# Rework of the kernel's two tails: sharing the last state-times-C multiply, reordering the last routing work, and summing the two expert results on the tensor engine into PSUM

A Trainium2 kernel in raw Bass, reviewed for correctness before it was run.

## The reference

~~~python
import numpy as np
import jax
import jax.numpy as jnp
def _softmax(x, axis=-1):
    return jax.nn.softmax(x, axis=axis)
def _gelu(x):
    return jax.nn.gelu(x, approximate=True)
def _silu(x):
    return jax.nn.silu(x)
def _sigmoid(x):
    return jax.nn.sigmoid(x)
def _layernorm(x, axis=-1, eps=1e-05):
    m = jnp.mean(x, axis=axis, keepdims=True)
    v = jnp.var(x, axis=axis, keepdims=True)
    return (x - m) / jnp.sqrt(v + eps)
def _scatter_add(tgt, idx, src, axis=0):
    return tgt.at[idx].add(src)
def _segment_sum(src, seg, n):
    return jax.ops.segment_sum(src, seg, n)
kernel_name = 'mk_seq_postln_d1_jaxref_r8_66d5f3'
def setup_inputs(seed: int=0):
    np.random.seed(seed)
    _w = jnp.asarray
    def _L0_attn_setup():
        import jax, jax.numpy as jnp
        import numpy as np
        D_MODEL = 128
        D_INNER = 256
        D_STATE = 16
        D_CONV = 4
        DT_RANK = 64
        B_SZ = 2
        L_SEQ = 256
        EPS = 1e-06
        def _silu(v):
            return v * jax.nn.sigmoid(v)
        key = jax.random.key(seed)
        ks = jax.random.split(key, 9)
        def g(k, shape, scale=0.02):
            return jax.random.normal(k, shape, jnp.float32) * scale
        return {'x': jax.random.normal(ks[0], (B_SZ, L_SEQ, D_MODEL), jnp.float32), 'ln_gamma': jnp.ones((D_MODEL,), jnp.float32), 'ln_beta': jnp.zeros((D_MODEL,), jnp.float32), 'in_proj_w': g(ks[1], (2 * D_INNER, D_MODEL)), 'conv_w': g(ks[2], (D_INNER, 1, D_CONV), 0.1), 'conv_b': g(ks[3], (D_INNER,), 0.1), 'x_proj_w': g(ks[4], (DT_RANK + 2 * D_STATE, D_INNER)), 'dt_proj_w': g(ks[5], (D_INNER, DT_RANK), 0.1), 'dt_proj_b': g(ks[6], (D_INNER,), 0.1), 'A_log': jnp.log(jnp.broadcast_to(jnp.arange(1, D_STATE + 1, dtype=jnp.float32), (D_INNER, D_STATE))), 'D': jnp.ones((D_INNER,), jnp.float32), 'out_proj_w': g(ks[7], (D_MODEL, D_INNER))}
    _L0_attn_in = _L0_attn_setup()
    def _L0_ffn_setup():
        import jax, jax.numpy as jnp
        import numpy as np
        D = 128
        H = 512
        E = 8
        K = 2
        B, S = (4, 256)
        key = jax.random.key(seed)
        ks = jax.random.split(key, 8)
        def lin(k, fan_in, shape):
            bound = 1.0 / np.sqrt(fan_in)
            return jax.random.uniform(k, shape, jnp.float32, -bound, bound)
        return {'x': jax.random.normal(ks[0], (B, S, D), jnp.float32), 'Wg': lin(ks[1], D, (D, E)), 'bg': lin(ks[2], D, (E,)), 'W1': lin(ks[3], D, (E, D, H)), 'b1': lin(ks[4], D, (E, H)), 'W2': lin(ks[5], H, (E, H, D)), 'b2': lin(ks[6], H, (E, D))}
    _L0_ffn_in = _L0_ffn_setup()
    _d = {'L0_attn_x': _L0_attn_in['x'], 'L0_attn_ln_gamma': _L0_attn_in['ln_gamma'], 'L0_attn_ln_beta': _L0_attn_in['ln_beta'], 'L0_attn_in_proj_w': _L0_attn_in['in_proj_w'], 'L0_attn_conv_w': _L0_attn_in['conv_w'], 'L0_attn_conv_b': _L0_attn_in['conv_b'], 'L0_attn_x_proj_w': _L0_attn_in['x_proj_w'], 'L0_attn_dt_proj_w': _L0_attn_in['dt_proj_w'], 'L0_attn_dt_proj_b': _L0_attn_in['dt_proj_b'], 'L0_attn_A_log': _L0_attn_in['A_log'], 'L0_attn_D': _L0_attn_in['D'], 'L0_attn_out_proj_w': _L0_attn_in['out_proj_w'], 'L0_ffn_Wg': _L0_ffn_in['Wg'], 'L0_ffn_bg': _L0_ffn_in['bg'], 'L0_ffn_W1': _L0_ffn_in['W1'], 'L0_ffn_b1': _L0_ffn_in['b1'], 'L0_ffn_W2': _L0_ffn_in['W2'], 'L0_ffn_b2': _L0_ffn_in['b2']}
    _x0 = _d['L0_attn_x']
    _d['L0_attn_x'] = jax.random.normal(jax.random.fold_in(jax.random.key(seed), 1), (2, 2048, 128), dtype=_x0.dtype)
    del _x0
    return _d
def reference(L0_attn_x, L0_attn_ln_gamma, L0_attn_ln_beta, L0_attn_in_proj_w, L0_attn_conv_w, L0_attn_conv_b, L0_attn_x_proj_w, L0_attn_dt_proj_w, L0_attn_dt_proj_b, L0_attn_A_log, L0_attn_D, L0_attn_out_proj_w, L0_ffn_Wg, L0_ffn_bg, L0_ffn_W1, L0_ffn_b1, L0_ffn_W2, L0_ffn_b2):
    def _L0_attn_ref(x, ln_gamma, ln_beta, in_proj_w, conv_w, conv_b, x_proj_w, dt_proj_w, dt_proj_b, A_log, D, out_proj_w):
        import jax, jax.numpy as jnp
        import numpy as np
        D_MODEL = 128
        D_INNER = 256
        D_STATE = 16
        D_CONV = 4
        DT_RANK = 64
        B_SZ = 2
        L_SEQ = 256
        EPS = 1e-06
        def _silu(v):
            return v * jax.nn.sigmoid(v)
        B, L, _ = x.shape
        mu = x.mean(-1, keepdims=True)
        var = x.var(-1, keepdims=True)
        h = (x - mu) / jnp.sqrt(var + EPS) * ln_gamma + ln_beta
        xz = jnp.einsum('bld,ed->bel', h, in_proj_w)
        u, z = jnp.split(xz, 2, axis=1)
        up = jnp.pad(u, ((0, 0), (0, 0), (D_CONV - 1, 0)))
        uc = jax.lax.conv_general_dilated(up, conv_w, (1,), 'VALID', dimension_numbers=('NCH', 'OIH', 'NCH'), feature_group_count=D_INNER)
        uc = _silu(uc + conv_b[None, :, None])
        x_dbl = jnp.einsum('bdl,ed->ble', uc, x_proj_w)
        dt, Bm, Cm = jnp.split(x_dbl, [DT_RANK, DT_RANK + D_STATE], axis=-1)
        delta = jnp.einsum('blr,dr->bdl', dt, dt_proj_w) + dt_proj_b[None, :, None]
        delta = jax.nn.softplus(delta)
        A = -jnp.exp(A_log)
        deltaA = jnp.exp(jnp.einsum('bdl,dn->bdln', delta, A))
        Bm = jnp.transpose(Bm, (0, 2, 1))
        Cm = jnp.transpose(Cm, (0, 2, 1))
        deltaB_u = jnp.einsum('bdl,bnl,bdl->bdln', delta, Bm, uc)
        def step(state, inp):
            dA, dBu, Ct = inp
            state = dA * state + dBu
            y = jnp.einsum('bdn,bn->bd', state, Ct)
            return (state, y)
        init = jnp.zeros((B, D_INNER, D_STATE), jnp.float32)
        _, ys = jax.lax.scan(step, init, (jnp.moveaxis(deltaA, 2, 0), jnp.moveaxis(deltaB_u, 2, 0), jnp.moveaxis(Cm, 2, 0)))
        y = jnp.moveaxis(ys, 0, 2)
        y = y + uc * D[None, :, None]
        y = y * _silu(z)
        out = jnp.einsum('bdl,ed->ble', y, out_proj_w)
        return out + x
    def _L0_ffn_ref(x, Wg, bg, W1, b1, W2, b2):
        import jax, jax.numpy as jnp
        import numpy as np
        D = 128
        H = 512
        E = 8
        K = 2
        B, S = (4, 256)
        B_, S_, D_ = x.shape
        xt = x.reshape(-1, D_)
        logits = xt @ Wg + bg
        scores = jax.nn.softmax(logits, axis=-1)
        topk_probs, topk_idx = jax.lax.top_k(scores, K)
        h = jnp.einsum('nd,edh->enh', xt, W1) + b1[:, None, :]
        h = jax.nn.gelu(h, approximate=False)
        eo = jnp.einsum('enh,ehd->end', h, W2) + b2[:, None, :]
        eo = jnp.transpose(eo, (1, 0, 2))
        sel = jnp.take_along_axis(eo, topk_idx[:, :, None], axis=1)
        out = jnp.einsum('nk,nkd->nd', topk_probs, sel)
        return out.reshape(B_, S_, D_)
    x = L0_attn_x
    x = _layernorm(x + _L0_attn_ref(x, L0_attn_ln_gamma, L0_attn_ln_beta, L0_attn_in_proj_w, L0_attn_conv_w, L0_attn_conv_b, L0_attn_x_proj_w, L0_attn_dt_proj_w, L0_attn_dt_proj_b, L0_attn_A_log, L0_attn_D, L0_attn_out_proj_w), axis=-1)
    x = _layernorm(x + _L0_ffn_ref(x, L0_ffn_Wg, L0_ffn_bg, L0_ffn_W1, L0_ffn_b1, L0_ffn_W2, L0_ffn_b2), axis=-1)
    return x
_drawn_inputs = setup_inputs
def setup_inputs(seed=0):
    import zlib
    import numpy as np
    out = dict(_drawn_inputs(seed))
    spreads = {'L0_attn_ln_gamma': (1.0, 0.6), 'L0_attn_ln_beta': (0.0, 0.8), 'L0_attn_D': (1.0, 0.6)}
    factors = {'L0_attn_in_proj_w': 8.0,
     'L0_attn_conv_w': 8.0,
     'L0_attn_conv_b': 8.0,
     'L0_attn_x_proj_w': 8.0,
     'L0_attn_dt_proj_w': 8.0,
     'L0_attn_dt_proj_b': 8.0,
     'L0_attn_A_log': 8.0,
     'L0_attn_out_proj_w': 8.0,
     'L0_ffn_bg': 4.295,
     'L0_ffn_b1': 8.0,
     'L0_ffn_b2': 6.759}
    for name, (base, spread) in spreads.items():
        noise = np.random.default_rng([zlib.crc32(name.encode()), seed]).standard_normal(out[name].shape)
        drawn = base * np.exp(spread * noise) if base else spread * noise
        out[name] = jnp.asarray(drawn.astype(out[name].dtype))
    for name, factor in factors.items():
        out[name] = (out[name] * factor).astype(out[name].dtype)
    return out
~~~

## The kernel before

This version passed the check below.

Parts that the change does not touch are left out, as marked.

~~~python
from contextlib import ExitStack
import concourse.bass as bass
from concourse import mybir
ALU = mybir.AluOpType
ACT = mybir.ActivationFunctionType
BF16 = mybir.dt.bfloat16
F32 = mybir.dt.float32
U32 = mybir.dt.uint32
AX_X = mybir.AxisListType.X
P = 128
B, L, D = 2, 2048, 128
DI, N, RANK, TAPS = 256, 16, 64, 4
E, H = 8, 512
T = 512
UNITS = B * L // T
TT = T // P
HALVES = DI // P
CH = P // N
ORDER = (0, 2, 1, 3)
QUADS = 8
STEPS = 4 * QUADS
HK = H // P
XP = RANK + 2 * N
NTOK = B * L
MAXT = 2 * NTOK // P + E - 1
ROOM = NTOK // P
REGION = ROOM + 1
ROWS = 2 * NTOK + 2 * E * P
WIDE = 132
K_PARTS = {"base": E, "thresholds": ROOM, "numbers": MAXT, "lane": E, "one8": E, "idc": TT, "spare": 2 * E, "fold": 4 * 32}
K_AT = {}
CONSTS = 0
# ... lines 33 to 49 left out
FILLS = fill_order()
KEPT_BUSY = {3: (4, "dt1", 1), 15: (3, "out", -1), 19: (6, "u1", 2), 23: (3, "z0", 2), 26: (4, "xn", -1), 28: (4, "xn", -1)}
DRAINED_BY_DVE = {(w, u) for w in ("logits", "ranks") for u in range(UNITS)} | {("out", UNITS - 1)} | {("T", 1), ("u0", 1), ("dt0", 0), ("dt1", 0)}
# ... lines 53 to 57 left out
def mamba_moe(nc, consts, bcsel, du_d, xs, results, x, ln_gamma, ln_beta, in_proj_w, conv_w, conv_b, x_proj_w,
              dt_proj_w, dt_proj_b, A_log, Dskip, out_proj_w, Wg, bg, W1, b1, W2, b2, out):
    with ExitStack() as ctx:
        def sb(name, shape, dt=F32):
            return ctx.enter_context(nc.sbuf_tensor(name, shape, dt))
        def sem(name):
            return ctx.enter_context(nc.semaphore(name))
# ... lines 65 to 188 left out
        is_second = sb("is_second", [P, 8])
        is_first = sb("is_first", [P, 8])
        prob = sb("prob", [P, 8])
        tail = sb("tail", [P, E], U32)
        fillb = sb("fillb", [P, E, WIDE])
        fills = sb("fills", [P, E, WIDE])
        ycomb = [hs[:, a, 2 * r:2 * r + 2, :].rearrange("p k (t d) -> p k t d", t=TT) for a in range(2) for r in range(2)]
        ycomb += [pre[:, 2 * r:2 * r + 2, :].rearrange("p k (t d) -> p k t d", t=TT) for r in range(2)]
        ycomb += [room[:].rearrange("p k (t d) -> p k t d", t=TT) for room in (relu, rest)]
        total = [hc[:, 0, r, :].rearrange("p (t d) -> p t d", t=TT) for r in range(4)]
        final = [hc[:, 1, r, :].rearrange("p (t d) -> p t d", t=TT) for r in range(4)]
        fst = [sb(f"fst{r}", [P, TT, 6]) for r in range(2)]
        fmv = [sb(f"fmv{r}", [P, TT, 2]) for r in range(4)]
        fveps = [sb(f"fveps{r}", [P, TT]) for r in range(4)]
        fnmean = [sb(f"fnmean{r}", [P, TT]) for r in range(4)]
        frstd = [sb(f"frstd{r}", [P, TT]) for r in range(4)]
        fnmr = [sb(f"fnmr{r}", [P, TT]) for r in range(4)]
        bank = [ctx.enter_context(nc.psum_tensor(f"bank{i}", [P, 512], F32)) for i in range(8)]
        dbank, Brep, ybank, fbank = bank[0:4], bank[4], bank[5], bank[6:8]
        first_b = square[:].rearrange("p t d -> p (t d)")
        first_du_bank = (bank[5], bank[6], bank[7], bank[5])
        xT_bank, h_bank, o_bank = bank[0:2], bank[2:4], bank[5:7]
        s_w = sem("weights_loaded")
        s_wt = sem("in_proj_and_conv_weights_loaded")
        s_wb = sem("conv_and_dt_biases_loaded")
        s_wx = sem("norm_and_projection_weights_loaded")
        s_w2 = sem("gate_weights_and_constants_loaded")
        s_w3 = sem("expert_weights_loaded")
        s_k = sem("pool_constants")
        s_al = sem("alog_permuted")
        s_tap = sem("taps_scaled")
# ... lines 220 to 256 left out
        s_dul0 = sem("first_du_spread_by_tile")
        s_fb = sem("first_B_copied")
        s_dr = sem("delta_pairs_spread")
        s_ex = sem("decay_done")
        s_bu0 = sem("first_inflow_done_by_tile")
        s_bu = sem("inflow_done")
        s_sc = sem("scan_done")
        s_st = sem("state_kept")
        s_hc = sem("hc_done")
        s_y = sem("y_added")
        s_yd = sem("y_gated")
        s_cst = sem("ln1_stats")
        s_cag = sem("ln1_aggr")
        s_tw = sem("two_on_the_diagonal")
        s_wc = sem("output_weights_centred")
        s_tm = sem("twice_minus_mean")
        s_sq = sem("ln1_squares")
        s_crs = sem("ln1_rstd")
        s_xn = sem("xn_done")
        s_top = sem("top_found")
        s_ti = sem("top_indexed")
        s_exs = sem("ex_shifted")
        s_oh = sem("one_hots")
        s_tk = sem("taken_done")
        s_gex = sem("gate_exp")
# ... lines 282 to 315 left out
        def drained(eng, f):
            by_dve, n = drains_up_to(f)
            eng.wait_ge(s_fv if by_dve else s_fd, n)
        block = ctx.enter_context(nc.Block())
        @block.sync
        def _(sp):
# ... lines 322 to 355 left out
            for dst, src in ((gam, ln_gamma), (bet, ln_beta)):
                sp.dma_start(dst[:], src.unsqueeze(1)).then_inc(s_wx, 16)
            sp.dma_start(wxp_raw, x_proj_w).then_inc(s_wx, 16)
            sp.dma_start(wdt_raw, dt_proj_w.rearrange("(h p) r -> p h r", p=P)).then_inc(s_wx, 16)
# ... lines 360 to 428 left out
            def load_sum(u):
                for k in range(2):
                    sp.dma_start(ycomb[u][:, k], results[bass.ds(NTOK * k + T * u, T), :]
                                 .rearrange("(p t) d -> p t d", p=P)).then_inc(c_in[u], 16)
            def store(u):
                sp.wait_ge(s_fin, u + 1)
                sp.dma_start(out[u % 2, bass.ds(u // 2 * T, T), :].rearrange("(p t) d -> p t d", p=P),
                             final[u % 4]).then_inc(s_out[u % 4], 16)
            for r in range(8):
                sp.wait_ge(e_sc[r], 16 * ((MAXT + 7 - r) // 8))
            sp.wait_ge(s_hc, 2 * QUADS * UNITS)
            sp.wait_ge(s_y, QUADS * UNITS)
            for u in range(UNITS):
                load_sum(u)
            for u in range(UNITS):
                store(u)
            for r in range(4):
                sp.wait_ge(s_out[r], 16 * (UNITS // 4))
        @block.gpsimd
        def _(pool):
            chain = [0]
            def link(ins):
                chain[0] += 1
                ins.then_inc(s_k, 1)
                pool.wait_ge(s_k, chain[0])
            link(nc.gpsimd.memset(ident[:], 0.0))
            link(nc.gpsimd.affine_select(out=ident[:], in_=ident[:], compare_op=ALU.not_equal, fill=1.0, base=0,
                                         pattern=[[-1, P]], channel_multiplier=1))
            link(nc.gpsimd.memset(minus_half[:], -0.5))
            def rsqrt(ve, rs, nm, product, moments, eps, done, u):
                nc.gpsimd.tensor_scalar(ve[:], moments[:, :, 1], eps, None, ALU.add).then_inc(done, 1)
                nc.gpsimd.tensor_scalar(nm[:], moments[:, :, 0], -1.0, None, ALU.mult).then_inc(done, 1)
                pool.wait_ge(done, 4 * u + 2)
# ... lines 462 to 473 left out
            def relu_plus_exp(u):
                pool.wait_ge(s_e, u + 2)
                drained(pool, fill_of(u, "dt1"))
                nc.gpsimd.tensor_tensor(relu[:], relu[:], rest[:], ALU.add).then_inc(s_rl, 1)
            def first_relu_plus_exp():
                for h in range(HALVES):
# ... lines 480 to 482 left out
                ins.then_inc(s_rl, 1)
            def times_c(Q, pair):
                u, q = Q // QUADS, Q % QUADS
                pool.wait_ge(s_sc, 4 * Q + 2 * pair + 2)
                after(pool, s_y, Q - 1)
                if q == 0 and pair == 0:
                    drained(pool, fill_of(u, "c"))
                two = slice(pair, 4, 2)
                nc.gpsimd.tensor_tensor(hc[:, Q % 2, two, :], hs[:, Q % 2, two, :],
                                        Crep[u % 3][:].unsqueeze(1).broadcast_to([P, 2, T]), ALU.mult).then_inc(s_hc, 1)
            def back_spread(u):
                pool.wait_ge(s_sq, u + 1)
                after(pool, s_xn, u)
                nc.gpsimd.tensor_scalar(cveps[:], squares[:], 1.0 / D, 1e-5, ALU.mult, ALU.add).then_inc(s_crs, 2)
                pool.wait_ge(s_crs, 4 * u + 2)
                nc.gpsimd.tensor_tensor(crstd[:], cveps[:], minus_half[:], ALU.pow).then_inc(s_crs, 1)
# ... lines 499 to 501 left out
            def add_log(u):
                pool.wait_ge(s_lin, u - 1)
                nc.gpsimd.tensor_tensor(delta[u % 2][:], delta[u % 2][:], minus_w[:], ALU.add).then_inc(s_bend, 1)
            def less_negative(u):
                pool.wait_ge(s_neg, u)
# ... lines 507 to 522 left out
            def name_rows(u):
                pool.wait_ge(s_xn, u + 1)
                pool.wait_ge(s_ti, u + 1)
                row = xn[u % 2]
                nc.gpsimd.tensor_scalar(row[:, :, D], idc, float(T * u), None, ALU.add).then_inc(s_row, 1)
                nc.gpsimd.tensor_copy(row[:, :, D + 1], topi[:, :, 0]).then_inc(s_row, 1)
            def weigh_rows(u):
# ... lines 530 to 534 left out
                nc.gpsimd.tensor_tensor(row[:, :, D + 3], second[:], row[:, :, D + 2], ALU.subtract).then_inc(s_row, 1)
            def list_rows(u, n):
                if n == 0:
                    pool.wait_ge(s_po, u + 1)
                    pool.wait_ge(s_row, 5 * u + 5)
                    nc.gpsimd.tensor_tensor(carrier[:, u:u + 1], one8[:, 0:1], one8[:, 0:1], ALU.mult)
                nc.gpsimd.indirect_dma_start(
                    out=xs, out_offset=bass.IndirectOffsetOnAxis(ap=pos[u % 2][:, n:n + 1], axis=0),
                    in_=xn[u % 2][:, n % TT, :], in_offset=None).then_inc(s_scat[u % 2], 16)
            def host(j):
                late = j + 1 < UNITS
                for slot in range(2 * QUADS):
                    times_c(QUADS * j + slot // 2, slot % 2)
                    if slot == 12 and j + 3 < UNITS:
                        front_rstd(j + 3)
                    if j == 0 and slot == 1:
                        front_rstd(2)
                    if slot == 7 and late and j >= 1:
                        add_log(j + 1)
                    if slot == 7 and j >= 1:
                        back_spread(j - 1)
                    if slot == 9 and late:
                        less_negative(j + 1)
                    if slot == 10 and late:
                        delta_u(j + 1)
                    if slot == (5 if j else 7) and late:
                        relu_plus_exp(j + 1)
                    if j >= 2:
                        if slot == 1:
                            shift_ex(j - 2)
                        if slot == 3:
                            mask_ranks(j - 2)
                        if slot == 6:
                            places(j - 2)
                            name_rows(j - 2)
                            weigh_rows(j - 2)
                        listing = (11, 12, 13, 14) if late else (8, 9, 10, 11)
                        if slot in listing:
                            first_row = 2 * listing.index(slot)
                            list_rows(j - 2, first_row)
                            list_rows(j - 2, first_row + 1)
            front_rstd(0)
            front_rstd(1)
            pool.wait_ge(s_zero, 8)
            for p in range(4):
                rows = sel[32 * p:32 * p + 32, p % 2, :, :].rearrange("r m (n c) -> r m n c", c=CH)
# ... lines 581 to 588 left out
            link(nc.gpsimd.memset(fillb[:], 0.0))
            nc.gpsimd.tensor_tensor(twice[:], ident[:], ident[:], ALU.add).then_inc(s_tw, 1)
            pool.wait_ge(s_w2, 64)
            nc.gpsimd.tensor_copy(fills[:, :, D], spare[:, 0:E]).then_inc(s_idle, 1)
            nc.gpsimd.tensor_copy(fills[:, :, D + 1], lane).then_inc(s_idle, 1)
            nc.gpsimd.tensor_copy(fillb[:, :, D], spare[:, E:2 * E]).then_inc(s_idle, 1)
            nc.gpsimd.tensor_copy(fillb[:, :, D + 1], lane[:, E - 1:E].broadcast_to([P, E])).then_inc(s_idle, 1)
            first_relu_plus_exp()
            for j in range(UNITS):
                host(j)
            last = UNITS - 1
            shift_ex(last - 1)
            name_rows(last - 1)
            mask_ranks(last - 1)
            places(last - 1)
            weigh_rows(last - 1)
            for n in range(TT):
                list_rows(last - 1, n)
            back_rstd(last)
            for n in range(TT, 2 * TT):
                list_rows(last - 1, n)
            shift_ex(last)
            name_rows(last)
            mask_ranks(last)
            places(last)
            weigh_rows(last)
            for n in range(2 * TT):
                list_rows(last, n)
            def scatter(n):
                pool.wait_ge(e_id, n + 1)
                pool.wait_ge(e_ob, n + 1)
                nc.gpsimd.tensor_tensor(carrier[:, UNITS + n:UNITS + n + 1], one8[:, 0:1], one8[:, 0:1], ALU.mult)
# ... lines 621 to 625 left out
            for u in range(UNITS):
                pool.wait_ge(s_fe2, 2 * u + 2)
                after(pool, s_fin, u - 3)
                nc.gpsimd.tensor_tensor(frstd[u % 4][:], fveps[u % 4][:], minus_half[:], ALU.pow).then_inc(s_fr2, 1)
                pool.wait_ge(s_fr2, 2 * u + 1)
                nc.gpsimd.tensor_tensor(fnmr[u % 4][:], fnmean[u % 4][:], frstd[u % 4][:], ALU.mult).then_inc(s_fr2, 1)
        @block.tensor
        def _(pe):
# ... lines 634 to 682 left out
            def late_weights():
# ... lines 684 to 687 left out
                nc.tensor.transpose(bank[3][:, 0:32], alog_nc, ident[0:32, 0:32])
                nc.tensor.transpose(bank[3][:, 32:64], b1_raw, ident[0:32, 0:32]).then_inc(s_pT, 1)
            def first_z(h):
                pe.wait_ge(s_pe, 3)
# ... lines 692 to 717 left out
            def spread_pair(R):
# ... lines 719 to 724 left out
                if r in (0, 8):
                    pe.wait_ge(s_dl, 2 * u + (1 if r == 0 else 2))
                after(pe, s_sc, 2 * R - 2)
                q, odd = r // 2, r % 2
# ... lines 729 to 736 left out
                if k == 1:
                    drained(pe, fill_of(0, "c"))
                if k == 2:
                    drained(pe, fill_of(1, "T"))
                if k == 3:
                    pe.wait_ge(s_bu0, 1)
                nc.tensor.matmul(first_du_bank[k][:], sel[rows, odd, 0, :], du[rows, 0, :]).then_inc(s_dul0, 1)
            def add_states(Q):
                u, q = Q // QUADS, Q % QUADS
                pe.wait_ge(s_hc, 2 * Q + 2)
                if q % 4 == 0:
                    after(pe, s_yd, 2 * u + q // 4)
                for j in range(4):
                    ins = nc.tensor.matmul(ybank[32 * j:32 * j + 32, :], fold[:, q % 4, :], hc[:, Q % 2, j, :],
                                           start=(q % 4 == 0), stop=(q % 4 == 3))
                ins.then_inc(s_y, 1)
            def add_skip(u, h):
                nc.tensor.matmul(ybank[:], skip[:, h, :], uc[u % 3][:, h, :], start=False, stop=False)
            def out_proj(u, ts):
                mbank = fbank[fill_of(u, "out") % 2]
                if 0 in ts:
                    front_bank(u, "out")
# ... lines 759 to 786 left out
            def ranks(u):
# ... lines 788 to 795 left out
                ins.then_inc(s_ff, 1)
            def idle_tail(times):
                for _ in range(times):
                    nc.tensor.matmul(dbank[3][:], ones[:], idle_rhs[:])
# ... lines 800 to 907 left out
            pe.wait_ge(s_w2, 64)
            spread_b(0)
            spread_c(0)
            xhat_T(1)
            idle(14)
            for j in range(UNITS):
                host(j)
            last = UNITS - 1
            add_states(QUADS * UNITS - 2)
            add_states(QUADS * UNITS - 1)
            ranks(last - 1)
            idle_tail(5)
            out_proj(last, (0, 1, 2, 3))
            idle_tail(30)
            xn_T(last)
            logits(last)
            ranks(last)
            idle_tail(64)
            def x_T(n):
                pe.wait_ge(e_g[n % 8], 16 * (n // 8 + 1))
                after(pe, e_xe, n - 1)
                nc.tensor.transpose(xT_bank[n % 2][:, 0:P], xg[:, n % 8, 0:D], ident[:]).then_inc(e_xT, 1)
            def hidden(n):
                pe.wait_ge(e_xe, n + 1)
                pe.wait_ge(e_w[n % 4], 16 * (n // 4 + 1))
                after(pe, e_ge, n - 1)
                for k in range(HK):
# ... lines 935 to 947 left out
            chosen = {}
            for n in range(MAXT + 2):
                if n < MAXT:
                    chosen[n] = index(etab[0:1, n:n + 1], mybir.EngineType.PE, E - 1)
                    x_T(n)
                if 1 <= n <= MAXT:
                    hidden(n - 1)
                if n >= 2:
                    output(n - 2, chosen[n - 2])
        @block.scalar
        def _(act):
            def filled(u, what):
                f = fill_of(u, what)
                act.wait_ge(s_ff, f + 1)
                return fbank[f % 2]
            def xhats(u, ts=range(TT)):
                act.wait_ge(s_frs, 4 * u + 4)
                after(act, s_ff, fill_of(u - 1, "T") + 1 if u else 0)
                for t in ts:
                    ins = nc.scalar.activation(xhat[:, t, :], xin[u % 4][:, t, :], ACT.Identity, bias=nmr[:, t:t + 1],
                                               scale=rstd[:, t:t + 1])
                if TT - 1 in ts:
                    ins.then_inc(s_xh, 1)
            def h_evac(u):
                o = filled(u, "T")
                if u >= 2:
                    nc.scalar.copy(hT[u % 2][:, 0:TAPS - 1], hT[u % 2][:, T:]).then_inc(s_carry, 1)
                    act.wait_ge(s_carry, u - 1)
                nc.scalar.activation(hT[u % 2][:, TAPS - 1:], o[:], ACT.Identity, bias=bet[:], scale=gam[:]).then_inc(s_fd, 1)
            def u_evac(u, h):
                o = filled(u, ("u0", "u1")[h])
                if u == 2:
                    drained(act, fill_of(1, "u0"))
                nc.scalar.activation(pre[:, 2 * h, :], o[:], ACT.Identity, bias=cb[:, h:h + 1]).then_inc(s_fd, 1)
            def z_evac(u, h):
                o = filled(u, ("z0", "z1")[h])
# ... lines 984 to 1006 left out
            def c_evac(u):
                o = filled(u, "c")
                after(act, s_hc, 2 * QUADS * (u - 2))
                nc.scalar.copy(Crep[u % 3][:], o[:]).then_inc(s_fd, 1)
            def abs_relu(u, h):
                if h == 0:
# ... lines 1013 to 1057 left out
            def keep(Q):
                act.wait_ge(s_sc, 4 * Q + 4)
                nc.scalar.copy(state[:, Q // QUADS % 2, Q % QUADS, :], hs[:, Q % 2, :, T - 1]).then_inc(s_st, 1)
            def residual(u):
                after(act, s_xn, u)
# ... lines 1063 to 1132 left out
                        if g == 24:
                            z_evac(j + 2, 1)
                        if g == 26:
                            silus(j + 2)
                        if g == 31:
                            xdbl_evac(j + 2)
            def first_host(g):
                if g == 3:
                    u_evac(1, 1)
                if g == 5:
                    z_evac(1, 0)
                    z_evac(1, 1)
                    silus(1)
                if g == 8:
                    xhats(2)
                if g == 10:
                    xdbl_evac(1)
                if g == 11:
                    abs_relu(1, 0)
# ... lines 1152 to 1211 left out
                                               bias=b1T[:, bass.ds(e * HK + k, 1)])
                ins.then_inc(e_ge, 1)
            act.wait_ge(s_plan, 14)
            for n in range(MAXT):
                gelu(n, index(etab[0:1, n:n + 1], mybir.EngineType.Activation, E - 1))
            for u in range(UNITS):
                act.wait_ge(s_fr2, 2 * u + 2)
                after(act, s_out[u % 4], 16 * (u // 4))
                for t in range(TT):
                    ins = nc.scalar.activation(final[u % 4][:, t, :], total[u % 4][:, t, :], ACT.Identity,
                                               bias=fnmr[u % 4][:, t:t + 1], scale=frstd[u % 4][:, t:t + 1])
                ins.then_inc(s_fin, 1)
        @block.vector
        def _(dve):
            nc.vector.memset(idle_rhs[:], 1.0).then_inc(s_zero, 1)
            nc.vector.memset(ones[:], 1.0).then_inc(s_zero, 1)
            nc.vector.memset(state[:], 0.0).then_inc(s_zero, 1)
            for b in range(B):
                nc.vector.memset(hT[b][:, 0:TAPS - 1], 0.0).then_inc(s_zero, 1)
            def moments(st, src, mvar, s1, s2, u):
                for t in range(TT):
                    ins = nc.vector.bn_stats(st[:, t, :], src[:, t, :])
                ins.then_inc(s1, 1)
                dve.wait_ge(s1, u + 1)
# ... lines 1236 to 1250 left out
            for h in range(HALVES):
                dve.wait_ge(s_pT, h + 1)
                nc.vector.tensor_copy(wtapT[:, h].rearrange("p k c -> p (k c)"), bank[h][:]).then_inc(s_pe, 1)
            dve.wait_ge(s_pT, 3)
            nc.vector.tensor_copy(wzT[:].rearrange("p h c -> p (h c)"), bank[2][:, 0:256]).then_inc(s_pe, 1)
            nc.vector.tensor_copy(wxpT[:].rearrange("p h c -> p (h c)"), bank[3][:, 0:2 * XP]).then_inc(s_pe, 1)
            nc.vector.tensor_copy(wdtT[0:RANK].rearrange("p h c -> p (h c)"), bank[3][0:RANK, 256:512]).then_inc(s_pe, 1)
            nc.vector.memset(sel[:], 0.0).then_inc(s_zero, 1)
            front_stats(1)
# ... lines 1260 to 1265 left out
            dve.wait_ge(s_pT, 4)
            nc.vector.tensor_copy(woutT[:].rearrange("p h c -> p (h c)"), bank[2][:, 0:256]).then_inc(s_pe, 1)
            nc.vector.tensor_copy(aexp[:], bank[3][:, 0:32]).then_inc(s_pe, 1)
            nc.vector.tensor_copy(b1T[:], bank[3][:, 32:64]).then_inc(s_pe, 1)
            def first_relu(h):
                f = fill_of(0, ("dt0", "dt1")[h])
# ... lines 1272 to 1292 left out
            def first_log(h):
                d = delta[0][:, h, :]
                dve.wait_ge(s_ln0, h + 1)
                nc.vector.scalar_tensor_tensor(d, minus_w[:, h, :], 1.0, d, ALU.add, ALU.add).then_inc(s_bend0, 1)
            def first_delta(h):
                d = delta[0][:, h, :]
                dve.wait_ge(s_bend0, h + 1)
                dve.wait_ge(s_rl, 1)
                nc.vector.scalar_tensor_tensor(d, d, 0.0, relu[:, h, :], ALU.min, ALU.add).then_inc(s_dl, 1)
            def first_du(h):
                dve.wait_ge(s_dl, h + 1)
                nc.vector.tensor_tensor(du[:, h, :], delta[0][:, h, :], uc[0][:, h, :], ALU.mult).then_inc(s_du, 1)
            def second_u():
                f = fill_of(1, "u0")
                dve.wait_ge(s_ff, f + 1)
                nc.vector.tensor_scalar(pre[:, 0, :], fbank[f % 2][:], cb[:, 0:1], None, ALU.add).then_inc(s_fv, 1)
            def inflow(Q):
                u, q = Q // QUADS, Q % QUADS
# ... lines 1311 to 1315 left out
            def first_inflow(k):
                if k == 0:
                    dve.wait_ge(s_fb, 1)
                dve.wait_ge(s_dul0, k + 1)
                nc.vector.tensor_tensor(flow[0][:, ORDER[k], :], first_du_bank[k][:], first_b, ALU.mult).then_inc(s_bu0, 1)
            def first_steps(g):
                if g == 0:
# ... lines 1323 to 1331 left out
            def scan(G):
                Q, j = G // 4, ORDER[G % 4]
                dve.wait_ge(s_ex, G + 1)
                if Q >= 1 and G % 4 == 0:
                    dve.wait_ge(s_bu, Q)
                    after(dve, s_hc, 2 * (Q - 1))
                    after(dve, s_st, Q - 1)
                nc.vector.tensor_tensor_scan(hs[:, Q % 2, j, :], dbank[G % 4][:], flow[Q % 3][:, j, :],
                                             state[:, Q // QUADS % 2, Q % QUADS, j:j + 1], ALU.mult, ALU.add)\
                    .then_inc(s_sc, 1)
            def post(u, h):
                dve.wait_ge(s_y, QUADS * u + 4 * h + 4)
                if h == 0 and u >= 1:
                    dve.wait_ge(s_ff, fill_of(u - 1, "out") + 1)
                nc.vector.tensor_tensor(yg[:, h, :], ybank[:], sz[u % 3][:, h, :], ALU.mult).then_inc(s_yd, 1)
            def centre_weights():
                dve.wait_ge(s_pe, 6)
                nc.vector.reduce_sum(wsum[:], woutT[:], AX_X).then_inc(s_wc, 1)
                dve.wait_ge(s_wc, 1)
                nc.vector.tensor_scalar(wsum[:], wsum[:], -1.0 / D, None, ALU.mult).then_inc(s_wc, 1)
                dve.wait_ge(s_wc, 2)
                nc.vector.tensor_tensor(woutT[:], woutT[:], wsum[:].unsqueeze(2).broadcast_to([P, HALVES, D]), ALU.add)\
                    .then_inc(s_wc, 1)
            def residual(u):
                f = fill_of(u, "out")
                dve.wait_ge(s_ff, f + 1)
                after(dve, s_xn, u)
                nc.vector.scalar_tensor_tensor(res[:].rearrange("p t d -> p (t d)"),
                                               xin[u % 4][:].rearrange("p t d -> p (t d)"), 2.0, fbank[f % 2][:],
                                               ALU.mult, ALU.add).then_inc(s_fv, 1)
            def back_stats(u):
                drained(dve, fill_of(u, "out"))
                after(dve, s_crs, 4 * u)
                moments(cst, res, cmv, s_cst, s_cag, 0)
            def best_two(u):
                f = fill_of(u, "logits")
                dve.wait_ge(s_ff, f + 1)
                nc.vector.tensor_tensor(lg[:], fbank[f % 2][:, 0:TT * E].rearrange("p (t e) -> p t e", e=E),
                                        bg_rep[:].unsqueeze(1).broadcast_to([P, TT, E]), ALU.add).then_inc(s_fv, 1)
                drained(dve, f)
                after(dve, s_exs, u)
# ... lines 1373 to 1379 left out
                ins.then_inc(s_ti, 1)
            def one_hots(u):
                dve.wait_ge(s_ti, u + 1)
                after(dve, s_ma, u)
                nc.vector.tensor_tensor(oh[:], lane.unsqueeze(1).unsqueeze(1).broadcast_to([P, 2, TT, E]),
                                        topi[:, :, 0:2].rearrange("p t k -> p k t").unsqueeze(3)
                                        .broadcast_to([P, 2, TT, E]), ALU.is_equal).then_inc(s_oh, 1)
                dve.wait_ge(s_oh, u + 1)
                if u >= 1:
                    dve.wait_ge(s_ff, fill_of(u - 1, "ranks") + 1)
                nc.vector.tensor_tensor(taken[:], oh[:, 0], oh[:, 1], ALU.add).then_inc(s_tk, 1)
            def ranks(u):
                f = fill_of(u, "ranks")
# ... lines 1393 to 1395 left out
                nc.vector.tensor_tensor(rank[:], counts[:, 0:TT, :], run[:].unsqueeze(1).broadcast_to([P, TT, E]),
                                        ALU.add).then_inc(s_rk, 1)
                dve.wait_ge(s_rk, u + 1)
                nc.vector.tensor_tensor(run[:], run[:], counts[:, TT, :], ALU.add).then_inc(s_fv, 1)
            def place(u):
                dve.wait_ge(s_gex, u + 1)
# ... lines 1402 to 1408 left out
            def host(j):
                late = j + 1 < UNITS
                add_at = 16
                for g in range(STEPS):
# ... lines 1413 to 1420 left out
                    if g == 0 and j >= 2:
                        one_hots(j - 2)
                    if g == 6 and j >= 2:
                        ranks(j - 2)
# ... lines 1425 to 1427 left out
                        place(j - 2)
                    if g == add_at and j == 0:
                        add_log(j + 1)
                    if g == 9 and j == 0:
                        centre_weights()
                    if g == 23:
                        post(j, 0)
                    if g == 21 and j + 3 < UNITS:
                        front_stats(j + 3)
                    if g == 30 and j >= 1:
                        best_two(j - 1)
                    if g == 31 and j == UNITS - 1:
                        one_hots(j - 1)
            dve.wait_ge(s_w2, 64)
            nc.vector.tensor_copy(run[:], base).then_inc(s_zero, 1)
            dve.wait_ge(s_zero, 9)
            first_log(0)
            first_delta(0)
            first_du(0)
            first_log(1)
            for j in range(UNITS):
                host(j)
            last = UNITS - 1
            post(last, 1)
            ranks(last - 1)
            place(last - 1)
            residual(last)
            back_stats(last)
            best_two(last)
            one_hots(last)
            ranks(last)
            place(last)
            drained(dve, fill_of(last, "ranks"))
# ... lines 1461 to 1466 left out
            plan(nc.vector.tensor_tensor(count[:], run[:], base, ALU.subtract))
            plan(nc.vector.tensor_tensor(over, count[:].unsqueeze(2).broadcast_to([P, E, ROOM]),
                                         thresholds.unsqueeze(1).broadcast_to([P, E, ROOM]), ALU.is_gt))
            plan(nc.vector.reduce_sum(tiles[:], over, AX_X))
# ... lines 1471 to 1485 left out
            def row_facts(n):
# ... lines 1487 to 1494 left out
                nc.vector.scalar_tensor_tensor(prob[:, r], row[:, D + 3:D + 4], is_second[:, r], row[:, D + 2:D + 3],
                                               ALU.mult, ALU.add).then_inc(e_pr, 1)
                after(dve, e_sc[n % 8], 16 * (n // 8))
                nc.vector.scalar_tensor_tensor(idn[:, r], is_second[:, r], float(NTOK), row[:, D:D + 1],
                                               ALU.mult, ALU.add).then_inc(e_id, 1)
            def finish_tile(n, e):
                r = slice(n % 8, n % 8 + 1)
                dve.wait_ge(e_o, n + 1)
                nc.vector.tensor_tensor(ytmp[:, n % 2, :], o_bank[n % 2][:, 0:D], b2_rep[:, bass.ds(e * D, D)],
                                        ALU.add).then_inc(e_ot, 1)
                dve.wait_ge(e_ot, n + 1)
                dve.wait_ge(e_pr, n + 1)
# ... lines 1507 to 1509 left out
                nc.vector.scalar_tensor_tensor(ybuf[:, n % 8, :], xg[:, n % 8, 0:D], is_first[:, r], yprob[:, n % 2, :],
                                               ALU.mult, ALU.add).then_inc(e_ob, 1)
            dve.wait_ge(s_w3, 32)
            chosen = {}
            for n in range(MAXT + 2):
                if n < MAXT:
                    chosen[n] = index(etab[0:1, n:n + 1], mybir.EngineType.DVE, E - 1)
                    x_evac(n)
                if 1 <= n <= MAXT:
                    row_facts(n - 1)
                if n >= 2:
                    finish_tile(n - 2, chosen[n - 2])
            def add_pair(u):
                dve.wait_ge(c_in[u], 32)
                after(dve, s_fin, u - 3)
                nc.vector.tensor_tensor(total[u % 4], ycomb[u][:, 0], ycomb[u][:, 1], ALU.add).then_inc(c_1, 1)
                dve.wait_ge(c_1, u + 1)
                after(dve, s_fa2, u - 1)
                for t in range(TT):
                    ins = nc.vector.bn_stats(fst[u % 2][:, t, :], total[u % 4][:, t, :])
                ins.then_inc(s_fs2, 1)
            def moments2(u):
                dve.wait_ge(s_fs2, u + 1)
                after(dve, s_fe2, 2 * (u - 3))
                for t in range(TT):
                    ins = nc.vector.bn_aggr(fmv[u % 4][:, t, :], fst[u % 2][:, t, :])
                ins.then_inc(s_fa2, 1)
                dve.wait_ge(s_fa2, u + 1)
                after(dve, s_fr2, 2 * (u - 3))
                nc.vector.tensor_scalar(fveps[u % 4][:], fmv[u % 4][:, :, 1], 1e-5, None, ALU.add).then_inc(s_fe2, 1)
                nc.vector.tensor_scalar(fnmean[u % 4][:], fmv[u % 4][:, :, 0], -1.0, None, ALU.mult).then_inc(s_fe2, 1)
            for u in range(UNITS):
                add_pair(u)
                moments2(u)
_INS = ["L0_attn_x", "L0_attn_ln_gamma", "L0_attn_ln_beta", "L0_attn_in_proj_w", "L0_attn_conv_w", "L0_attn_conv_b",
        "L0_attn_x_proj_w", "L0_attn_dt_proj_w", "L0_attn_dt_proj_b", "L0_attn_A_log", "L0_attn_D",
        "L0_attn_out_proj_w", "L0_ffn_Wg", "L0_ffn_bg", "L0_ffn_W1", "L0_ffn_b1", "L0_ffn_W2", "L0_ffn_b2"]
def kernel(**inputs):
    import numpy as np
    import concourse.bacc as bacc
    from concourse.bass_utils import run_bass_kernel_spmd
    nc = bacc.Bacc("TRN2", target_bir_lowering=False, num_devices=1)
    arrays, args = {}, []
    for name in _INS:
        a = np.ascontiguousarray(inputs[name])
        arrays[name] = a
        args.append(nc.dram_tensor(name, a.shape, mybir.dt.from_np(a.dtype), kind="ExternalInput").ap())
# ... lines 1557 to 1569 left out
    made = [nc.dram_tensor(n, arrays[n].shape, F32, kind="ExternalInput").ap() for n in ("consts", "bcsel")]
    du_d = nc.dram_tensor("du_d", (2, HALVES, 4, CH, 4 * T), F32, kind="Internal").ap()
    xs = nc.dram_tensor("xs", ((E * REGION + E) * P, WIDE), F32, kind="Internal").ap()
    results = nc.dram_tensor("results", (ROWS, D), F32, kind="Internal").ap()
    out = nc.dram_tensor("out", (B, L, D), F32, kind="ExternalOutput").ap()
# ... lines 1575 to 1578 left out
~~~

## The change

The change shortens the serial stretches after the scan and after the expert loop. The last half-quad of the state-times-C product moves from GpSimd to VectorE under its own semaphore `s_hcl`, and the remaining routing work of units 5 to 7 is rearranged around it, with filler matmuls keeping the tensor engine busy. In the final phase, identity matmuls add each token's two expert rows into eight separate PSUM banks. VectorE then only takes statistics, and ScalarE normalises straight from PSUM.

~~~diff
--- before.py
+++ after.py
@@ -194,9 +194,8 @@
         fills = sb("fills", [P, E, WIDE])
         ycomb = [hs[:, a, 2 * r:2 * r + 2, :].rearrange("p k (t d) -> p k t d", t=TT) for a in range(2) for r in range(2)]
         ycomb += [pre[:, 2 * r:2 * r + 2, :].rearrange("p k (t d) -> p k t d", t=TT) for r in range(2)]
         ycomb += [room[:].rearrange("p k (t d) -> p k t d", t=TT) for room in (relu, rest)]
-        total = [hc[:, 0, r, :].rearrange("p (t d) -> p t d", t=TT) for r in range(4)]
         final = [hc[:, 1, r, :].rearrange("p (t d) -> p t d", t=TT) for r in range(4)]
         fst = [sb(f"fst{r}", [P, TT, 6]) for r in range(2)]
         fmv = [sb(f"fmv{r}", [P, TT, 2]) for r in range(4)]
         fveps = [sb(f"fveps{r}", [P, TT]) for r in range(4)]
@@ -206,8 +205,9 @@
         bank = [ctx.enter_context(nc.psum_tensor(f"bank{i}", [P, 512], F32)) for i in range(8)]
         dbank, Brep, ybank, fbank = bank[0:4], bank[4], bank[5], bank[6:8]
         first_b = square[:].rearrange("p t d -> p (t d)")
         first_du_bank = (bank[5], bank[6], bank[7], bank[5])
+        total = [b[:].rearrange("p (t d) -> p t d", t=TT) for b in bank]
         xT_bank, h_bank, o_bank = bank[0:2], bank[2:4], bank[5:7]
         s_w = sem("weights_loaded")
         s_wt = sem("in_proj_and_conv_weights_loaded")
         s_wb = sem("conv_and_dt_biases_loaded")
@@ -262,8 +262,9 @@
         s_bu = sem("inflow_done")
         s_sc = sem("scan_done")
         s_st = sem("state_kept")
         s_hc = sem("hc_done")
+        s_hcl = sem("last_hc_pair_done")
         s_y = sem("y_added")
         s_yd = sem("y_gated")
         s_cst = sem("ln1_stats")
         s_cag = sem("ln1_aggr")
@@ -435,9 +436,10 @@
                 sp.dma_start(out[u % 2, bass.ds(u // 2 * T, T), :].rearrange("(p t) d -> p t d", p=P),
                              final[u % 4]).then_inc(s_out[u % 4], 16)
             for r in range(8):
                 sp.wait_ge(e_sc[r], 16 * ((MAXT + 7 - r) // 8))
-            sp.wait_ge(s_hc, 2 * QUADS * UNITS)
+            sp.wait_ge(s_hc, 2 * QUADS * UNITS - 1)
+            sp.wait_ge(s_hcl, 1)
             sp.wait_ge(s_y, QUADS * UNITS)
             for u in range(UNITS):
                 load_sum(u)
             for u in range(UNITS):
@@ -543,9 +545,10 @@
                     in_=xn[u % 2][:, n % TT, :], in_offset=None).then_inc(s_scat[u % 2], 16)
             def host(j):
                 late = j + 1 < UNITS
                 for slot in range(2 * QUADS):
-                    times_c(QUADS * j + slot // 2, slot % 2)
+                    if late or slot < 2 * QUADS - 1:
+                        times_c(QUADS * j + slot // 2, slot % 2)
                     if slot == 12 and j + 3 < UNITS:
                         front_rstd(j + 3)
                     if j == 0 and slot == 1:
                         front_rstd(2)
@@ -567,9 +570,9 @@
                         if slot == 6:
                             places(j - 2)
                             name_rows(j - 2)
                             weigh_rows(j - 2)
-                        listing = (11, 12, 13, 14) if late else (8, 9, 10, 11)
+                        listing = (11, 12, 13, 14) if late else (8, 9, 10)
                         if slot in listing:
                             first_row = 2 * listing.index(slot)
                             list_rows(j - 2, first_row)
                             list_rows(j - 2, first_row + 1)
@@ -596,19 +599,23 @@
             first_relu_plus_exp()
             for j in range(UNITS):
                 host(j)
             last = UNITS - 1
+            for n in (6, 7):
+                list_rows(last - 2, n)
             shift_ex(last - 1)
             name_rows(last - 1)
             mask_ranks(last - 1)
             places(last - 1)
             weigh_rows(last - 1)
-            for n in range(TT):
+            for n in (0, 1):
                 list_rows(last - 1, n)
             back_rstd(last)
-            for n in range(TT, 2 * TT):
+            for n in (2, 3, 4, 5):
                 list_rows(last - 1, n)
             shift_ex(last)
+            for n in (6, 7):
+                list_rows(last - 1, n)
             name_rows(last)
             mask_ranks(last)
             places(last)
             weigh_rows(last)
@@ -742,12 +749,15 @@
                     pe.wait_ge(s_bu0, 1)
                 nc.tensor.matmul(first_du_bank[k][:], sel[rows, odd, 0, :], du[rows, 0, :]).then_inc(s_dul0, 1)
             def add_states(Q):
                 u, q = Q // QUADS, Q % QUADS
-                pe.wait_ge(s_hc, 2 * Q + 2)
+                last_quad = Q == QUADS * UNITS - 1
+                pe.wait_ge(s_hc, 2 * Q + (1 if last_quad else 2))
                 if q % 4 == 0:
                     after(pe, s_yd, 2 * u + q // 4)
-                for j in range(4):
+                for j in ORDER:
+                    if last_quad and j == 1:
+                        pe.wait_ge(s_hcl, 1)
                     ins = nc.tensor.matmul(ybank[32 * j:32 * j + 32, :], fold[:, q % 4, :], hc[:, Q % 2, j, :],
                                            start=(q % 4 == 0), stop=(q % 4 == 3))
                 ins.then_inc(s_y, 1)
             def add_skip(u, h):
@@ -913,17 +923,18 @@
             for j in range(UNITS):
                 host(j)
             last = UNITS - 1
             add_states(QUADS * UNITS - 2)
+            idle_tail(6)
             add_states(QUADS * UNITS - 1)
             ranks(last - 1)
-            idle_tail(5)
+            idle_tail(2)
             out_proj(last, (0, 1, 2, 3))
-            idle_tail(30)
+            idle_tail(20)
             xn_T(last)
             logits(last)
             ranks(last)
-            idle_tail(64)
+            idle_tail(60)
             def x_T(n):
                 pe.wait_ge(e_g[n % 8], 16 * (n // 8 + 1))
                 after(pe, e_xe, n - 1)
                 nc.tensor.transpose(xT_bank[n % 2][:, 0:P], xg[:, n % 8, 0:D], ident[:]).then_inc(e_xT, 1)
@@ -953,8 +964,16 @@
                 if 1 <= n <= MAXT:
                     hidden(n - 1)
                 if n >= 2:
                     output(n - 2, chosen[n - 2])
+            for _ in range(28):
+                nc.tensor.matmul(bank[7][:], ones[:], idle_rhs[:])
+            for u in range(UNITS):
+                pe.wait_ge(c_in[u], 32)
+                for k in range(2):
+                    ins = nc.tensor.matmul(bank[u][:], ident[:], ycomb[u][:, k].rearrange("p t d -> p (t d)"),
+                                           start=(k == 0), stop=(k == 1))
+                ins.then_inc(c_1, 1)
         @block.scalar
         def _(act):
             def filled(u, what):
                 f = fill_of(u, what)
@@ -1138,9 +1157,9 @@
                             xdbl_evac(j + 2)
             def first_host(g):
                 if g == 3:
                     u_evac(1, 1)
-                if g == 5:
+                if g == 7:
                     z_evac(1, 0)
                     z_evac(1, 1)
                     silus(1)
                 if g == 8:
@@ -1217,9 +1236,9 @@
             for u in range(UNITS):
                 act.wait_ge(s_fr2, 2 * u + 2)
                 after(act, s_out[u % 4], 16 * (u // 4))
                 for t in range(TT):
-                    ins = nc.scalar.activation(final[u % 4][:, t, :], total[u % 4][:, t, :], ACT.Identity,
+                    ins = nc.scalar.activation(final[u % 4][:, t, :], total[u][:, t, :], ACT.Identity,
                                                bias=fnmr[u % 4][:, t:t + 1], scale=frstd[u % 4][:, t:t + 1])
                 ins.then_inc(s_fin, 1)
         @block.vector
         def _(dve):
@@ -1343,8 +1362,15 @@
                 dve.wait_ge(s_y, QUADS * u + 4 * h + 4)
                 if h == 0 and u >= 1:
                     dve.wait_ge(s_ff, fill_of(u - 1, "out") + 1)
                 nc.vector.tensor_tensor(yg[:, h, :], ybank[:], sz[u % 3][:, h, :], ALU.mult).then_inc(s_yd, 1)
+            def last_times_c():
+                Q = QUADS * UNITS - 1
+                dve.wait_ge(s_sc, 4 * Q + 4)
+                dve.wait_ge(s_y, Q - 1)
+                nc.vector.tensor_tensor(hc[:, Q % 2, 1:4:2, :], hs[:, Q % 2, 1:4:2, :],
+                                        Crep[(UNITS - 1) % 3][:].unsqueeze(1).broadcast_to([P, 2, T]), ALU.mult)\
+                    .then_inc(s_hcl, 1)
             def centre_weights():
                 dve.wait_ge(s_pe, 6)
                 nc.vector.reduce_sum(wsum[:], woutT[:], AX_X).then_inc(s_wc, 1)
                 dve.wait_ge(s_wc, 1)
@@ -1433,12 +1459,10 @@
                     if g == 23:
                         post(j, 0)
                     if g == 21 and j + 3 < UNITS:
                         front_stats(j + 3)
-                    if g == 30 and j >= 1:
+                    if g == 30 and j >= 1 and late:
                         best_two(j - 1)
-                    if g == 31 and j == UNITS - 1:
-                        one_hots(j - 1)
             dve.wait_ge(s_w2, 64)
             nc.vector.tensor_copy(run[:], base).then_inc(s_zero, 1)
             dve.wait_ge(s_zero, 9)
             first_log(0)
@@ -1447,8 +1471,11 @@
             first_log(1)
             for j in range(UNITS):
                 host(j)
             last = UNITS - 1
+            last_times_c()
+            best_two(last - 1)
+            one_hots(last - 1)
             post(last, 1)
             ranks(last - 1)
             place(last - 1)
             residual(last)
@@ -1518,16 +1545,13 @@
                 if 1 <= n <= MAXT:
                     row_facts(n - 1)
                 if n >= 2:
                     finish_tile(n - 2, chosen[n - 2])
-            def add_pair(u):
-                dve.wait_ge(c_in[u], 32)
-                after(dve, s_fin, u - 3)
-                nc.vector.tensor_tensor(total[u % 4], ycomb[u][:, 0], ycomb[u][:, 1], ALU.add).then_inc(c_1, 1)
+            def sum_stats(u):
                 dve.wait_ge(c_1, u + 1)
                 after(dve, s_fa2, u - 1)
                 for t in range(TT):
-                    ins = nc.vector.bn_stats(fst[u % 2][:, t, :], total[u % 4][:, t, :])
+                    ins = nc.vector.bn_stats(fst[u % 2][:, t, :], total[u][:, t, :])
                 ins.then_inc(s_fs2, 1)
             def moments2(u):
                 dve.wait_ge(s_fs2, u + 1)
                 after(dve, s_fe2, 2 * (u - 3))
@@ -1538,9 +1562,9 @@
                 after(dve, s_fr2, 2 * (u - 3))
                 nc.vector.tensor_scalar(fveps[u % 4][:], fmv[u % 4][:, :, 1], 1e-5, None, ALU.add).then_inc(s_fe2, 1)
                 nc.vector.tensor_scalar(fnmean[u % 4][:], fmv[u % 4][:, :, 0], -1.0, None, ALU.mult).then_inc(s_fe2, 1)
             for u in range(UNITS):
-                add_pair(u)
+                sum_stats(u)
                 moments2(u)
 _INS = ["L0_attn_x", "L0_attn_ln_gamma", "L0_attn_ln_beta", "L0_attn_in_proj_w", "L0_attn_conv_w", "L0_attn_conv_b",
         "L0_attn_x_proj_w", "L0_attn_dt_proj_w", "L0_attn_dt_proj_b", "L0_attn_A_log", "L0_attn_D",
         "L0_attn_out_proj_w", "L0_ffn_Wg", "L0_ffn_bg", "L0_ffn_W1", "L0_ffn_b1", "L0_ffn_W2", "L0_ffn_b2"]
~~~

## The check

The check is the build for the chip, then a run in the instruction-level simulator with its race detector on. The run must end, and the outputs must be finite and agree with the reference within bounds. The ways it can end:

A. it passes
B. a data race: two accesses to the same memory (SBUF, PSUM or DRAM) that nothing orders, a PSUM bank conflict among them
C. a semaphore race: a wait that different increments can meet, or an increment or clear that is not ordered with a wait and can change what the wait sees
D. deadlock or hang: instructions wait on each other for ever, whether the build finds the cycle, the simulator stops, or the run times out
E. NaN or inf turns up in an output or on the way
F. wrong values: finite, but they differ from the reference by more than the check allows
G. a read of memory that was never written or still holds another tile's data, or an access out of bounds
H. the build refuses the kernel: no space, an operand or instruction that the hardware rules do not allow, or a check of the builder such as low-precision accumulation
I. the chip stops the program with an error

## The review, before the run

**Filler matmuls between the last two `add_states`.** This is the riskiest place. `idle_tail` is unchanged and writes `dbank[3][:]`, which is `bank[3]`. Its first call used to come after `add_states(63)`, which waited for `s_hc >= 128`. The 128th increment came from `times_c(63, 1)`, which waits for `s_sc >= 256`, so every scan had finished with the decay banks.

The new `idle_tail(6)` stands after `add_states(62)` and before `add_states(63)`. The newest wait in front of it is `s_hc >= 2*62 + 2 = 126`. That increment is `times_c(62, 1)`, whose own wait is `s_sc >= 4*62 + 2 + 2 = 252`. Only scans 0 to 251 are known to be complete.

Scan 255 reads `dbank[G % 4][:]` with 255 % 4 = 3, the same bank. `bank[3]` holds the decay of G = 255 from the spread matmul, through ScalarE's `s_ex` step, until `s_sc` reaches 256. The last pair spread, R = 127, itself needs only `s_sc >= 252`.

A later order could come only from VectorE work after scan 255. Its first increment there is `s_hcl`, and PE waits for that inside `add_states(63)`, after the filler. In PE's `host(7)`, a wait on `s_fv` for `logits(6)` would give the order. That drain belongs to the fill two places later, however, and that fill (`out(7)`) follows the filler. No shown line orders the six writes of `bank[3]` against VectorE's read, nor against ScalarE's decay step.

GpSimd takes roughly 2 µs for a 1024-element product, so scan 255 may well have ended in practice and the values may survive. The order is still missing.

**Last product on VectorE.** `last_times_c` waits for `s_sc >= 256` and `s_y >= 62`, so `hc[:, 1]` is free after `add_states(61)`. The slice `1:4:2` equals pair 1. `Crep[1]` has no direct wait, but its fill is ordered through GpSimd's `drained` wait, `s_hc`, PE and `s_y`. Safe.

**Counts.** `s_hc` ends at 127. PE waits for 127, then for `s_hcl >= 1` before j = 1. SP waits for 127 and `s_hcl`. `ORDER` ends with 3, so `ins.then_inc(s_y, 1)` still follows all four quadrants. The shown `scan` and `c_evac` waits stay at or below 124. An omitted wait for 128 would hang.

**Routing order.** `list_rows(5, 6..7)` moves after `host(7)`, and `list_rows(6, 6..7)` moves after `shift_ex(7)`. Totals per `s_scat` are unchanged. `xn[1]` and `pos[1]` are rewritten only for unit 7. `best_two(6)` and `one_hots(6)` need `s_exs >= 6`, `s_ma >= 6` and fills from `host(7)`, all available. The order of `s_fv` increments is unchanged. No cycle found.

**Sums in PSUM.** UNITS = 8, one bank each, so nothing is reused. `c_in[u] >= 32` covers both loads. The loads follow all `e_sc`, hence `e_ob` and the last reads of the transpose, hidden and output banks. The 28 fillers write `bank[7]`, whose fill readers precede the plan that the expert loop needs. `c_1` gets eight increments. ScalarE reads bank u only after `s_fr2`, by which time VectorE has moved on.

**Buffers, shapes, numerics.** `ycomb` already received float32 DMA, `ident` is float32, and the 512 columns fill one bank. `start` and `stop` bracket two matmuls. `final` in `hc[:, 1]` is written long after `add_states(63)`. `frstd` and `fnmr` keep their `s_fin` guard. Multiplying by an identity adds only zeros.

**First unit.** Moving `z_evac(1, ...)` from g = 5 to g = 7 keeps the drain order. It could hang only if PE stalled on that bank before a spread needed by g <= 6, which looks unlikely.

**Least trust:** `idle_tail(6)`, because of `bank[3]`.

Chances: A 14%, B 74%, C 1%, D 4%, E 1%, F 4%, G 1%, H 1%, I 0%.

Forecast: B

## The result

The version failed with a data race.

~~~text
PsumBankConflict: PSUM bank conflict (core 0): PE WRITE(bank3) and the earlier DVE READ(bank3) both use PSUM bank 3, partitions 0-31, and nothing orders them: the earlier instruction is DVE instruction #542 and engine PE is only synchronized with DVE instructions through #537. Two engines may not access one 2048-byte PSUM bank within the same 32-partition quadrant at the same time, reads included and whether or not their bytes overlap (here partitions 0-127 on DVE and 0-127 on PE): the bank is one single-ported RAM per partition and the hardware does not arbitrate. On trn2 the NEFF runs to completion and NRT reports TRAINIUM_NC_ERROR_TYPE_PSUM_COLLISION (NRT_EXEC_COMPLETED_WITH_ERR, code 1004), a colliding read can return corrupted data and a colliding Activation or DVE write is mostly dropped; measured for every pairing of a PE write, an Activation read or write and a DVE read or write in one block, clean across quadrants and across banks. Order the two with a semaphore wait, or put them on different banks. (neuron-cc's scheduler fences such pairs, in a pass concourse does not run; Tile serializes the accesses to each PSUM bank.)
Prior Instruction I-13100 : DVE TensorScalarPtr wait:S[decay_done]>=256 out=[dt.float32@hs_set+3584:[[4096, 128], [1, 512]]] in=[dt.float32@bank3_set:[[512, 128], [1, 512]], dt.float32@state_set+63:[[64, 128], [1, 1]], dt.float32@flow0_set+1536:[[2048, 128], [1, 512]]] op0=AluOpType.mult reverse0=False op1=AluOpType.add reverse1=False apply_transpose=False is_tensor_scalar_addr=False is_scalar_tensor_tensor=True is_tensor_tensor_scan=True negate_second_output=False  update:S[scan_done]++1
Current Instruction I-5056 :  PE Matmult out=[dt.float32@bank3_set:[[512, 128], [1, 512]]] in=[dt.bfloat16@idle_rhs_set:[[512, 128], [1, 512]], dt.bfloat16@ones_set:[[128, 128], [1, 128]]] start_tensor_calc=True stop_tensor_calc=True tile_size=(128, 128) tile_position=(0, 0) 
~~~

## The repair

A later version passed the same check. Against the failing version:

~~~diff
--- before.py
+++ after.py
@@ -918,19 +918,21 @@
             pe.wait_ge(s_w2, 64)
             spread_b(0)
             spread_c(0)
             xhat_T(1)
             idle(14)
             for j in range(UNITS):
                 host(j)
             last = UNITS - 1
             add_states(QUADS * UNITS - 2)
-            idle_tail(6)
+            pe.wait_ge(s_sc, STEPS * UNITS - 3)
+            for _ in range(6):
+                nc.tensor.matmul(dbank[0][:], ones[:], idle_rhs[:])
             add_states(QUADS * UNITS - 1)
             ranks(last - 1)
             idle_tail(2)
             out_proj(last, (0, 1, 2, 3))
             idle_tail(20)
             xn_T(last)
             logits(last)
             ranks(last)
             idle_tail(60)
~~~

## Why

The fault is the line `idle_tail(6)`, newly placed between `add_states(QUADS * UNITS - 2)` and `add_states(QUADS * UNITS - 1)`. `idle_tail` writes `dbank[3][:]`, and `dbank` is `bank[0:4]`, so each filler writes all 128 partitions of bank 3.

The prior instruction in the message is the scan of G = 255. It waits for `decay_done` >= 256, which is `dve.wait_ge(s_ex, G + 1)`. It reads `dbank[G % 4]`, and 255 % 4 = 3. Its output offset fits too: Q = 63 and `ORDER[3]` = 3 give 1 * 2048 + 3 * 512 = 3584.

The newest shown wait on PE ahead of the fillers is in `add_states(62)`: `s_hc` >= 2 * 62 + 2 = 126. The increment that reaches 126 is `times_c(62, 1)`, which waited for `s_sc` >= 4 * 62 + 2 * 1 + 2 = 252. So, by the shown lines, PE knows that scans 0 to 251 have finished, and nothing about 252 to 255. The last pair spread, R = 127, shows only `after(pe, s_sc, 2 * R - 2)` on this semaphore, again 252.

The tool agrees, in its own numbering, that the read is not covered: PE is ordered after DVE only through #537, and the read is #542. Which source line #537 is cannot be counted, since lines of `host` are left out.

Before the change the first filler after the loop stood behind `add_states(63)`, which waited for `s_hc` >= 128. That increment came from `times_c(63, 1)`, after `s_sc` >= 256. The filler was therefore ordered after scan 255. Moving part of the filler ahead of `add_states(63)` lost this order.

The repair changes two things, and the argument needs both.

- `pe.wait_ge(s_sc, STEPS * UNITS - 3)` waits for 32 * 8 - 3 = 253, so scan 252 has finished.
- The six matmuls now write `dbank[0]`. Scan 252 is the last scan that reads bank 0, because 252 % 4 = 0; the next use of that bank is in the expert loop. Scans 253, 254 and 255 read banks 1, 2 and 3.

Bank 0's decay step is ordered as well, since scan 252 waited for `s_ex` >= 253.

The wait alone, with bank 3 kept, would still leave scan 255 unordered. Bank 0 alone, with only 252 known, would leave scan 252 unordered. Neither half was run by itself. Waiting for `s_sc` >= 256 and keeping bank 3 would also give the order, but the filler would start only after the last scan (not run).

This is a cure and not a silenced check: by the shown lines the fillers now follow the other engines' scan-phase uses of their bank.

The later `idle_tail(2)`, `idle_tail(20)` and `idle_tail(60)` still write bank 3 in the passing version. They come after `add_states(63)`, whose `pe.wait_ge(s_hcl, 1)` follows VectorE's wait for `s_sc` >= 256 in `last_times_c`.

The repair leaves everything else in the change as it was: the product moved to VectorE, the routing order, the sums in PSUM, the 28 fillers on `bank[7]` and the z move to g = 7. None of it caused this failure.

The message does not settle whether the fillers and the scan overlapped in time, or whether the outputs of the failing version would have matched. In that run the read was the earlier access. ScalarE's decay step of G = 255 on bank 3 was equally unordered by the shown lines, but the tool reported only the VectorE read.

## On a chip

The fault could do harm on a chip: the Trainium skill's page "PSUM — Partial Sum Buffer" has a TensorE write and a VectorE read of one bank and quadrant at the same time raise `PSUM_COLLISION` (status 1004) and return wrong data to the reader. By the code, a filler landing after ScalarE's decay step and before scan 255 would also replace the decay with 128.0, the sum over 128 rows of ones. Whether the two meet in time on a chip is not run.

## The review in hindsight

The review forecast B and named the failing line, the bank and the reader. The deciding step was to trace the newest wait ahead of the filler back to what it proves: "That increment is `times_c(62, 1)`, whose own wait is `s_sc >= 4*62 + 2 + 2 = 252`", then to set scan 255 and 255 % 4 = 3 against it. The tool's pair is exactly that one.

One statement was too narrow: "A later order could come only from VectorE work after scan 255." Scan 255's own increment of `s_sc` to 256 would serve, and the repair orders its fillers with a direct PE wait on `s_sc`. No shown PE line ahead of the filler waits for 256, so the conclusion stands.

The suspicions it closed or left small, among them the counts of `s_hc`, the routing order and the move to g = 7, agree with the later version, which kept all of these and passed.

## What to carry to other kernels

A filler matmul whose result nobody reads is still a PSUM write, so when it moves, find the last reader and writer of its bank on the other engines and the semaphore value that proves they are done. Trace the newest wait ahead of it back to the count it really implies: here 126 products proved 252 scans, while bank 3 needed 256. When filler must run while banks drain in turn, consider the bank that falls free first, wait for that bank's own last reader and writer on the other engines, and check that the bank's next use is ordered after the filler.
